# A change to a kernel

A Trainium2 kernel in Tile for eight cores. Each change is traced through the code before it is run; then its result is given, and at the end why.

## The inputs

From the reference program:

~~~python
kernel_name = 'mk_adj_resnorm_d1_adj_r2_4fe635'
_drawn_inputs = setup_float32
def setup_float32(seed: int=0):
    np.random.seed(seed)
    _w = jnp.asarray
    def _rec_inputs():
        import jax
        import jax.numpy as jnp
        _gk = jax.random.key(0)
        x = 7.22e-05 + 1 * jax.random.normal(jax.random.fold_in(_gk, 1), (32, 256, 256), jnp.float32)
        _a = jax.random.bernoulli(jax.random.fold_in(_gk, 2), 0.0625, (32, 256, 256))
        _a = jnp.logical_or(_a, jnp.swapaxes(_a, -1, -2))
        _a = jnp.logical_or(_a, jnp.eye(256, dtype=bool))
        _af = _a.astype(jnp.float32)
        _af = _af * jax.random.uniform(jax.random.fold_in(_gk, 3), (32, 256, 256), jnp.float32, 0.05, 1)
        adj = _af
        return (x, adj)
    x, adj = _rec_inputs()
    def _L0_gnn_setup():
        import jax, jax.numpy as jnp
        import numpy as np
        EMBED_DIM = 256
        NUM_HEADS = 8
        HEAD_DIM = EMBED_DIM // NUM_HEADS
        SCALE = HEAD_DIM ** (-0.5)
        B, S = (16, 512)
        key = jax.random.key(0)
        ks = jax.random.split(key, 12)
        init = lambda k, shape: jax.random.normal(k, shape, dtype=jnp.float32) * EMBED_DIM ** (-0.5)
        return {'x': jax.random.normal(ks[0], (B, S, EMBED_DIM), dtype=jnp.float32), 'adj_matrix': jax.random.uniform(ks[1], (B, S, S), dtype=jnp.float32), 'bond_matrix': jax.random.uniform(ks[2], (B, S, S), dtype=jnp.float32), 'Wq': init(ks[3], (EMBED_DIM, EMBED_DIM)), 'bq': jnp.zeros((EMBED_DIM,), jnp.float32), 'Wk': init(ks[4], (EMBED_DIM, EMBED_DIM)), 'bk': jnp.zeros((EMBED_DIM,), jnp.float32), 'Wv': init(ks[5], (EMBED_DIM, EMBED_DIM)), 'bv': jnp.zeros((EMBED_DIM,), jnp.float32), 'Wo': init(ks[6], (EMBED_DIM, EMBED_DIM)), 'bo': jnp.zeros((EMBED_DIM,), jnp.float32), 'seq_len': S}
    _L0_gnn_all = _L0_gnn_setup()
    _L0_gnn_in = {k: v for k, v in _L0_gnn_all.items() if k in ('Wq', 'bq', 'Wk', 'bk', 'Wv', 'bv', 'Wo', 'bo')}
    del _L0_gnn_all
    return {'x': x, 'adj': adj, 'L0_gnn_Wq': _L0_gnn_in['Wq'], 'L0_gnn_bq': _L0_gnn_in['bq'], 'L0_gnn_Wk': _L0_gnn_in['Wk'], 'L0_gnn_bk': _L0_gnn_in['bk'], 'L0_gnn_Wv': _L0_gnn_in['Wv'], 'L0_gnn_bv': _L0_gnn_in['bv'], 'L0_gnn_Wo': _L0_gnn_in['Wo'], 'L0_gnn_bo': _L0_gnn_in['bo']}
def setup_float32(seed=0):
    import zlib
    import numpy as np
    out = dict(_drawn_inputs(seed))
    spreads = {'L0_gnn_bq': (0.0, 0.457),
     'L0_gnn_bk': (0.0, 0.57),
     'L0_gnn_bv': (0.0, 0.1),
     'L0_gnn_bo': (0.0, 0.1)}
    factors = {}
    for name, (base, spread) in spreads.items():
        noise = np.random.default_rng([zlib.crc32(name.encode()), seed]).standard_normal(out[name].shape)
        drawn = base * np.exp(spread * noise) if base else spread * noise
        out[name] = jnp.asarray(drawn.astype(out[name].dtype))
    for name, factor in factors.items():
        out[name] = (out[name] * factor).astype(out[name].dtype)
    return out
def setup_inputs():
    return {k: jnp.asarray(v).astype(jnp.bfloat16) for k, v in setup_float32(0).items()}
~~~

## The kernel

This version passes the check below. Lines that stand in the diff are not repeated here, as marked.

~~~python
from concourse import mybir
from concourse.masks import make_identity
from concourse.replica_groups import (
    CoreAddress,
    get_dma_mask_from_physical,
    logical_to_physical_core_id,
)
BF16 = mybir.dt.bfloat16
F32 = mybir.dt.float32
AF = mybir.ActivationFunctionType
ALU = mybir.AluOpType
AX = mybir.AxisListType
POOL = mybir.EngineType.Pool
SP = mybir.EngineType.SP
B, S, E, H, D = 4, 256, 256, 8, 32
EPS = 1e-5
SCALE2 = 2.0 * D ** -0.5
CORES = ("core_a", "core_b", "hbm")
def input_shard_spec():
    return {"x": (CORES, None, None), "adj": (CORES, None, None)}
def route_to_rank0(arm):
    rank = arm.logical % 8
    me = logical_to_physical_core_id(arm.logical, 0)
    dst = logical_to_physical_core_id(arm.logical - rank, 0)
    to = CoreAddress.from_physical(dst)
    return rank, to.pnc, to.rid, get_dma_mask_from_physical(me, dst)
def arrivals_at_rank0(arm):
    dst = logical_to_physical_core_id(arm.logical, 0)
    return sum(
        get_dma_mask_from_physical(logical_to_physical_core_id(arm.logical + r, 0), dst).bit_count()
        for r in range(1, 8)
    )
def kernel(tc, ins, outs):
# ... lines 34 to 39 stand in the diff
        tc.psum_pool(name="ps_s", bufs=2) as ps_s,
        tc.psum_pool(name="ps_m", bufs=3) as ps_m,
        tc.psum_pool(name="ps_c", bufs=1) as ps_c,
    ):
        xa = const.tile([128, B, 2, 2, E], BF16, name="xa")
        wn = {k: const.tile([128, 2, E], BF16, name=f"wn_{k}") for k in "qkvo"}
# ... lines 46 to 56 stand in the diff
        qk2 = [[const.tile([128, 2, S], BF16, name=f"qk23_{i}{g}") for g in range(2)] for i in range(2)]
        xaT = [const.tile([128, 2, 2, S], BF16, name=f"xaT{b}") for b in range(2)] + [xaT2[:, i] for i in range(2)]
        qT, kT = (
            [[const.tile([128, S], BF16, name=f"qk{i}{b}{g}") for g in range(2)] for b in range(2)]
            + [[qk2[i][g][:, n] for g in range(2)] for n in range(2)]
            for i in range(2)
# ... lines 63 to 103 stand in the diff
        nc.gpsimd.memset(eps[:], EPS)
        for b in range(B):
            nc.gpsimd.memset(va[b][:, :, :, D : D + 1], 1.0)
        nc.gpsimd.memset(cent[:], -1.0 / E)
        for g in range(2):
# ... lines 109 to 114 stand in the diff
            nc.vector.tensor_copy(o, i)
        def transposes(p, src):
            for ec in range(2):
                for j in range(2):
                    nc.tensor.transpose(
                        p[:, ec, j * 128 : (j + 1) * 128], src[:, j, ec * 128 : (ec + 1) * 128], ident[:]
                    )
        def transpose4(dst, src, copy):
            p = ps_m.tile([128, 2, 256], BF16, name="pt4", tag="m")
            transposes(p, src)
            copy(dst, p[:])
        def transpose_xa(b, copy):
            p = ps_m.tile([128, 2, 2, 256], BF16, name="pt8", tag="m")
            for i in range(2):
                transposes(p[:, i], xa[:, b, i])
            copy(xaT[b][:, :], p[:])
        def transpose_w(ks, g, copy):
            p = ps_m.tile([128, len(ks), 2, 128], BF16, name="ptw", tag="m")
            for n, k in enumerate(ks):
# ... lines 134 to 141 stand in the diff
                    p, wT[which][:, ec, g * 128 : (g + 1) * 128], xaT[b][:, 0, ec], start=ec == 0, stop=ec == 1
                )
        def proj_evac(which, b, g, p, eng):
            i = "qk".index(which)
            dst = (qT, kT)[i][b][g][:, :]
            bp = bias[:, i, g : g + 1]
            if eng == "act":
                nc.scalar.activation(dst, p, AF.Identity, bias=bp)
            else:
                nc.vector.tensor_scalar(dst, p, bp, None, op0=ALU.add)
        def proj_qk_mm(which, b):
            p = ps_m.tile([128, 2, S], F32, name="pq", tag="m")
            for g in range(2):
                proj_mm(which, b, g, p[:, g])
            return p
        def proj_qk_evac(which, b, p, eng):
            for g in range(2):
                proj_evac(which, b, g, p[:, g], eng)
        def proj_qk(which, b, eng):
            proj_qk_evac(which, b, proj_qk_mm(which, b), eng)
        def proj_qk_group(b, g, engs, split):
            if split:
                p = [
                    ps_m.tile([128, S], F32, name="pq0", tag="m")[:],
                    ps_c.tile([128, S], F32, name="pk0", tag="c")[:],
                ]
            else:
                pq = ps_m.tile([128, 2, S], F32, name="pqk", tag="m")
                p = [pq[:, 0], pq[:, 1]]
            for i, k in enumerate("qk"):
# ... lines 172 to 178 stand in the diff
                for ec in range(2):
                    nc.tensor.matmul(
                        p[:], wT[which][:, ec, g * 128 : (g + 1) * 128], xaT2[:, :, 0, ec],
                        start=ec == 0, stop=ec == 1,
                    )
                nc.scalar.activation(qk2[i][g][:], p[:], AF.Identity, bias=bias[:, i, g : g + 1])
        def proj_v(b, copy):
            p = ps_m.tile([128, 2, H, D], F32, name="pv", tag="m")
            for kc in range(2):
                for ec in range(2):
                    nc.tensor.matmul(
                        p[:, kc], xaT[b][:, 0, ec, kc * 128 : (kc + 1) * 128], wT["v"][:, ec],
                        start=ec == 0, stop=ec == 1,
                    )
# ... lines 193 to 213 stand in the diff
                        g, r = divmod(2 * u + hh, 4)
                        rw = slice(32 * r, 32 * r + 32)
                        nc.tensor.matmul(
# ... lines 217 to 237 stand in the diff
                )
# ... lines 239 to 299 stand in the diff
                        o[:, i], xaT[b][:, 0, ec, j * 128 : (j + 1) * 128], cent[:, ec],
                        start=i + ec == 0, stop=False,
# ... lines 302 to 317 stand in the diff
            w = E // 2
            while w:
# ... lines 320 to 397 stand in the diff
                hold["c"] = [pv_tile(), pv_tile(alt=True)]
                for rows in ((0, 1), (2, 3)):
                    for j in range(2):
                        pv_mm(p, j, pTs[p], hold["c"][j], rows)
            def attend_norm(p):
# ... lines 403 to 416 stand in the diff
            def warmup(n):
# ... lines 418 to 484 stand in the diff
                warmup(10)
                transpose4(xaT[0][:, 0], xa[:, 0, 0], dve_copy)
                transpose_w("q", 0, act_copy)
                transpose_w("k", 0, dve_copy)
                proj_qk_group(0, 0, ("act", "dve"), True)
                transpose4(xaT[0][:, 1], xa[:, 0, 1], dve_copy)
                units = [(b, u) for b in range(B) for u in range(4)]
# ... lines 492 to 530 stand in the diff
~~~

## The check

Each version is built for the chip and then run in the instruction-level simulator with its race detector on. The run must end, and the outputs must be finite and agree with the reference within bounds. A version can fail by a data race, a semaphore race, a deadlock, NaN or inf, wrong values, a read of memory that it has not written, or a refusal by the build. The simulator fills memory that was never written with NaN and refuses most reads of bytes that still belong to an earlier tile. Tile gives a tile its slot at its first write; tiles of one tag take their slots in the order in which the code first writes them, while other ready work may be reordered; a deadlock over slots is found when the kernel is built.

## Change 1, to the kernel above

~~~diff
--- before.py
+++ after.py
@@ -34,6 +34,7 @@
     nc = tc.nc
     x, adj, out = ins["x"], ins["adj"], outs[0]
     L = B - 1
+    HALVED = (2, 3)
     with (
         tc.sbuf_pool(name="const", bufs=1) as const,
         tc.sbuf_pool(name="work", bufs=2) as work,
@@ -46,11 +47,13 @@
         wTall = const.tile([128, 4, 2, E], BF16, name="wTall")
         wT = {k: wTall[:, i] for i, k in enumerate("qkvo")}
         bias = const.tile([128, 4, 2], BF16, name="bias")
+        bvp = const.tile([128, 2], BF16, name="bvp")
         bo2 = const.tile([128, E], BF16, name="bo2")
         ones = const.tile([128, 128], BF16, name="ones")
         half = const.tile([128, 2], F32, name="half")
         eps = const.tile([128, 1], F32, name="eps")
         ident = const.tile([128, 128], BF16, name="ident")
+        perm = const.tile([128, 2, 4, 2, D], BF16, name="perm")
         cent = const.tile([128, 2, E], BF16, name="cent")
         warm = const.tile([128, 256], BF16, name="warm")
         xaT2 = const.tile([128, 2, 2, 2, S], BF16, name="xaT23")
@@ -63,41 +66,36 @@
         )
         va = [const.tile([128, 2, H, D + 1], BF16, name=f"va{b}") for b in range(B)]
         rall = const.tile([128, B, 2, H], F32, name="rall")
-        y = [const.tile([128, 2, E], BF16, name=f"y{b}") for b in range(L)]
-        ylast = [const.tile([128, E], BF16, name=f"ylast{j}") for j in range(2)]
-        land = [const.tile([128, 7, 2, E], BF16, name=f"land{b}") for b in range(L)]
-        landlast = [const.tile([128, 7, E], BF16, name=f"landlast{j}") for j in range(2)]
-        landings = [t[:] for t in land + landlast]
-        def load(i, src, b0, b1):
-            nc.sync.dma_start(
-                out=xa[:, b0:b1, i], in_=src[b0:b1].rearrange("b (j p) e -> p b j e", p=128)
-            )
+        y = [const.tile([128, 2, E], BF16, name=f"y{b}") for b in range(2)]
+        yh = {(b, j): const.tile([128, E], BF16, name=f"yh{b}{j}") for b in HALVED for j in range(2)}
+        land = [const.tile([128, 7, 2, E], BF16, name=f"land{b}") for b in range(2)]
+        landh = {(b, j): const.tile([128, 7, E], BF16, name=f"landh{b}{j}") for b in HALVED for j in range(2)}
+        landings = [t[:] for t in land] + [t[:] for t in landh.values()]
+        def load(i, src, b):
+            nc.sync.dma_start(out=xa[:, b, i], in_=src[b].rearrange("(j p) e -> p j e", p=128))
         def load_w(k):
             nc.sync.dma_start(
                 out=wn[k][:], in_=ins[f"L0_gnn_W{k}"][:, :].rearrange("(g p) e -> p g e", p=128)
             )
-        nc.scalar.preload_act_table_set("natural_log_exp_and_others")
-        nc.vector.memset(warm[:], 0.0)
-        load(0, x, 0, 1)
-        load_w("q")
-        load_w("k")
-        load(1, adj, 0, 1)
-        load_w("v")
-        load(0, x, 1, 2)
-        load(1, adj, 1, 2)
-        load_w("o")
-        load(0, x, 2, 3)
-        load(0, x, 3, 4)
-        load(1, adj, 2, 3)
-        load(1, adj, 3, 4)
         def load_bias(i):
             src = ins[f"L0_gnn_b{'qkvo'[i]}"]
             nc.gpsimd.dma_start(out=bias[:, i], in_=src[:].rearrange("(g p) -> p g", p=128))
+        nc.scalar.preload_act_table_set("natural_log_exp_and_others")
+        nc.vector.memset(warm[:], 0.0)
+        load(0, x, 0)
+        load_w("q")
+        load_w("k")
+        load(1, adj, 0)
+        load_w("v")
+        load(0, x, 1)
+        load(1, adj, 1)
+        load_w("o")
+        for b in HALVED:
+            load(0, x, b)
+            load(1, adj, b)
         make_identity(nc, ident[:])
-        load_bias(0)
-        load_bias(1)
-        load_bias(2)
-        load_bias(3)
+        for i in range(4):
+            load_bias(i)
         nc.vector.memset(ones[:], 1.0)
         nc.vector.memset(bo2[:], 0.0)
         nc.gpsimd.memset(half[:], -0.5)
@@ -109,6 +107,9 @@
             nc.gpsimd.tensor_scalar(
                 cent[:, g, g * 128 : (g + 1) * 128], ident[:], -1.0 / E, None, op0=ALU.add
             )
+        nc.gpsimd.memset(perm[:], 0.0)
+        for g in range(2):
+            nc.gpsimd.tensor_copy(perm[:, g, :, g], ident[:].rearrange("p (r d) -> p r d", d=D))
         def act_copy(o, i):
             nc.scalar.activation(o, i, AF.Copy)
         def dve_copy(o, i):
@@ -134,8 +135,7 @@
                 for ec in range(2):
                     nc.tensor.transpose(p[:, n, ec], wn[k][:, g, ec * 128 : (ec + 1) * 128], ident[:])
             i = "qkvo".index(ks[0])
-            fs = slice(g * 128, (g + 1) * 128)
-            copy(wTall[:, i : i + len(ks), :, fs], p[:])
+            copy(wTall[:, i : i + len(ks), :, g * 128 : (g + 1) * 128], p[:])
         def proj_mm(which, b, g, p):
             for ec in range(2):
                 nc.tensor.matmul(
@@ -172,7 +172,7 @@
                 proj_mm(k, b, g, p[i])
             for i, k in enumerate("qk"):
                 proj_evac(k, b, g, p[i], engs[i])
-        def proj_pair(which, eng):
+        def proj_pair(which):
             i = "qk".index(which)
             for g in range(2):
                 p = ps_m.tile([128, 2, S], F32, name="pq2", tag="m")
@@ -193,21 +193,31 @@
             copy(va[b][:, :, :, 0:D], p[:])
         def prep_out(copy):
             p = ps_m.tile([128, 2, E], F32, name="pw", tag="m")
-            for fc in range(2):
+            for a in range(2):
+                for g in range(2):
+                    rows = wn["o"][:, g].rearrange("p (G r d) -> p r G d", G=2, d=D)
+                    nc.tensor.matmul(
+                        p[:, a], rows[:, 2 * a : 2 * a + 2], cent[:, g], start=g == 0, stop=g == 1
+                    )
+            copy(wT["o"], p[:])
+        def prep_bias_rows():
+            p = ps_m.tile([128, 2], F32, name="pbv", tag="m")
+            for a in range(2):
                 for g in range(2):
                     nc.tensor.matmul(
-                        p[:, fc], wn["o"][:, g, fc * 128 : (fc + 1) * 128], cent[:, g], start=g == 0, stop=g == 1
-                    )
-            copy(wT["o"], p[:])
+                        p[:, a : a + 1], perm[:, g, 2 * a : 2 * a + 2].rearrange("p r G d -> p (r G d)"),
+                        bias[:, 2, g : g + 1], start=g == 0, stop=g == 1,
+                    )
+            act_copy(bvp[:], p[:])
         def prep_bias():
             p = ps_m.tile([1, E], F32, name="pb", tag="m")
-            for g in range(2):
-                nc.tensor.matmul(p[:], bias[:, 2, g : g + 1], wT["o"][:, g], start=g == 0, stop=False)
+            for a in range(2):
+                nc.tensor.matmul(p[:], bvp[:, a : a + 1], wT["o"][:, a], start=a == 0, stop=False)
             for g in range(2):
                 nc.tensor.matmul(p[:], bias[:, 3, g : g + 1], cent[:, g], start=False, stop=g == 1)
             act_copy(bo2[0:1, :], p[:])
         def unit_mm(b, u):
-            if b < L:
+            if b not in HALVED:
                 s = ps_s.tile([128, 2, 2, S], F32, name="s", tag="s")
                 for kc in range(2):
                     for hh in range(2):
@@ -217,21 +227,24 @@
                             s[:, hh, kc], kT[b][g][rw, kc * 128 : (kc + 1) * 128], qT[b][g][rw, :],
                             start=True, stop=True,
                         )
-            else:
-                j, a = divmod(u, 2)
-                s = ps_s.tile([128, 2, 2, 2, 128], F32, name="s2", tag="s")
-                for g in range(2):
-                    for kc in range(2):
-                        for rr in range(2):
-                            r = 2 * a + rr
-                            rw = slice(32 * r, 32 * r + 32)
-                            nc.tensor.matmul(
-                                s[:, rr, g, kc], kT[b][g][rw, kc * 128 : (kc + 1) * 128],
-                                qT[b][g][rw, j * 128 : (j + 1) * 128], start=True, stop=True,
-                            )
+                return s
+            j, a = divmod(u, 2)
+            s = ps_s.tile([128, 2, 2, 2, 128], F32, name="s2", tag="s")
+            for g in range(2):
+                for kc in range(2):
+                    for rr in range(2):
+                        r = 2 * a + rr
+                        rw = slice(32 * r, 32 * r + 32)
+                        nc.tensor.matmul(
+                            s[:, rr, g, kc], kT[b][g][rw, kc * 128 : (kc + 1) * 128],
+                            qT[b][g][rw, j * 128 : (j + 1) * 128], start=True, stop=True,
+                        )
             return s
+        def parts(b, u):
+            n = 2 if (b, u) == (L, 3) else 4
+            return [slice(i, i + n) for i in range(0, 4, n)]
         def unit_mult(b, u, s):
-            if b < L:
+            if b not in HALVED:
                 m = work.tile([128, 2, 2, S], BF16, name="m", tag="sm", bufs=4)
                 nc.vector.tensor_tensor(
                     m[:], s[:], xaT[b][:, 1].unsqueeze(1).to_broadcast([128, 2, 2, S]), op=ALU.mult
@@ -239,61 +252,66 @@
                 return m
             j, a = divmod(u, 2)
             m = work.tile([128, 4, 2, 128], BF16, name="m2", tag="sm", bufs=4)
-            n = 2 if u == 3 else 4
-            for i in range(0, 4, n):
+            for i in parts(b, u):
+                n = i.stop - i.start
                 nc.vector.tensor_tensor(
-                    m[:, i : i + n], s[:].rearrange("p r g k q -> p (r g) k q")[:, i : i + n],
+                    m[:, i], s[:].rearrange("p r g k q -> p (r g) k q")[:, i],
                     xaT[b][:, 1, :, j * 128 : (j + 1) * 128].unsqueeze(1).to_broadcast([128, n, 2, 128]),
                     op=ALU.mult,
                 )
             return m
         def unit_exp(b, u, m, pT):
-            if b < L:
+            if b not in HALVED:
                 nc.scalar.activation(pT[:, 2 * u : 2 * u + 2], m[:], AF.Exp, scale=SCALE2)
                 return
             j, a = divmod(u, 2)
-            n = 2 if u == 3 else 4
-            for i in range(0, 4, n):
+            for i in parts(b, u):
                 nc.scalar.activation(
-                    pT[:, j, 4 * a + i : 4 * a + i + n], m[:, i : i + n], AF.Exp, scale=SCALE2
-                )
-        def pv_tile(alt=False):
+                    pT[:, j, 4 * a + i.start : 4 * a + i.stop], m[:, i], AF.Exp, scale=SCALE2
+                )
+        def pv_tile(alt=False, n=H):
             if alt:
-                return ps_m.tile([128, H, D + 1], F32, name="cm", tag="m")
-            return ps_c.tile([128, H, D + 1], F32, name="c", tag="c")
+                return ps_m.tile([128, n, D + 1], F32, name="cm", tag="m")
+            return ps_c.tile([128, n, D + 1], F32, name="c", tag="c")
         def flat(c):
             return c[:].rearrange("p h d -> p (h d)")[:, 0:256]
-        def pv_mm(b, j, pT, c, rows):
+        def pv_mm(b, j, pT, c, rows, base=0):
             for r in rows:
                 for g in range(2):
                     h = 4 * g + r
                     for kc in range(2):
-                        lhs = pT[:, h, kc, j * 128 : (j + 1) * 128] if b < L else pT[:, j, 2 * r + g, kc]
-                        nc.tensor.matmul(c[:, h], lhs, va[b][:, kc, h], start=kc == 0, stop=kc == 1)
-        def pv_norm(b, js, cs, outs):
-            for j, c in zip(js, cs):
-                nc.vector.reciprocal(rall[:, b, j].unsqueeze(2), c[:, :, D : D + 1])
-            for j, c, o in zip(js, cs, outs):
+                        if b in HALVED:
+                            lhs = pT[:, j, 2 * r + g, kc]
+                        else:
+                            lhs = pT[:, h, kc, j * 128 : (j + 1) * 128]
+                        nc.tensor.matmul(
+                            c[:, 2 * r + g - base], lhs, va[b][:, kc, h], start=kc == 0, stop=kc == 1
+                        )
+        def pv_norm(b, js, cs, outs, base=0):
+            n = cs[0].shape[1]
+            rs = [rall[:, b, j, base : base + n].unsqueeze(2) for j in js]
+            for r, c in zip(rs, cs):
+                nc.vector.reciprocal(r, c[:, :, D : D + 1])
+            for r, c, o in zip(rs, cs, outs):
                 nc.vector.tensor_tensor(
-                    o.rearrange("p (h d) -> p h d", d=D), c[:, :, 0:D],
-                    rall[:, b, j].unsqueeze(2).to_broadcast([128, H, D]), op=ALU.mult,
-                )
-        def ctx_T(js, cns, copy):
-            n = 128 * len(js)
-            pt = ps_m.tile([128, 2, n], BF16, name="pt", tag="m")
-            for i in range(len(js)):
-                for g in range(2):
+                    o.rearrange("p (h d) -> p h d", d=D), c[:, :, 0:D], r.to_broadcast([128, n, D]), op=ALU.mult
+                )
+        def ctx_T(cns, blocks, copy):
+            n = 128 * len(cns)
+            pt = ps_m.tile([128, len(blocks), n], BF16, name="pt", tag="m")
+            for i, cn in enumerate(cns):
+                for k, a in enumerate(blocks):
                     nc.tensor.transpose(
-                        pt[:, g, i * 128 : (i + 1) * 128], cns[i][:, g * 128 : (g + 1) * 128], ident[:]
-                    )
-            cT = work.tile([128, 2, n], BF16, name="cT", tag="cT")
+                        pt[:, k, i * 128 : (i + 1) * 128], cn[:, a * 128 : (a + 1) * 128], ident[:]
+                    )
+            cT = work.tile([128, len(blocks), n], BF16, name="cT", tag="cT", bufs=3)
             copy(cT[:], pt[:])
             return cT
-        def out_res(b, js):
-            if b < L:
+        def out_res(b, js, late=False):
+            if late:
+                o = ps_s.tile([128, 4, E], F32, name="ol", tag="s")[:, 0 : len(js)]
+            else:
                 o = ps_m.tile([128, len(js), E], F32, name="o", tag="m")
-            else:
-                o = ps_s.tile([128, 4, E], F32, name="ol", tag="s")[:, 0 : len(js)]
             for i, j in enumerate(js):
                 for ec in range(2):
                     nc.tensor.matmul(
@@ -302,16 +320,35 @@
                     )
                 nc.tensor.matmul(o[:, i], ones[:], bo2[:], start=False, stop=False)
             return o
-        def out_ctx(o, cT):
-            for i in range(o.shape[1]):
-                for g in range(2):
+        def out_ctx(o, cT, blocks=(0, 1), last=True):
+            n = o.shape[1]
+            for i in range(n):
+                for k, a in enumerate(blocks):
                     nc.tensor.matmul(
-                        o[:, i], cT[:, g, i * 128 : (i + 1) * 128], wT["o"][:, g],
-                        start=False, stop=g == 1 and i == o.shape[1] - 1,
-                    )
-        def norm_pool(b, o):
+                        o[:, i], cT[:, k, i * 128 : (i + 1) * 128], wT["o"][:, a],
+                        start=False, stop=last and k == len(blocks) - 1 and i == n - 1,
+                    )
+        def rstd_pool(ss):
+            n = ss.shape[1]
+            nc.gpsimd.tensor_scalar(ss[:], ss[:], 1.0 / E, EPS, op0=ALU.mult, op1=ALU.add)
+            nc.gpsimd.tensor_tensor(ss[:], ss[:], half[:, 0:n], op=ALU.pow)
+        def stats_act(o):
+            n = o.shape[1]
+            sq = work.tile([128, E], F32, name="sqa", tag="sqa")
+            ss = work.tile([128, n], F32, name="ssa", tag="ssa", bufs=4)
+            for j in range(n):
+                nc.scalar.activation(sq[:], o[:, j], AF.Square, accum_out=ss[:, j : j + 1])
+            return ss
+        def scale_pool(b, oc, ss):
+            nc.gpsimd.tensor_tensor(
+                y[b][:], oc[:], ss[:].unsqueeze(2).to_broadcast([128, 2, E]), op=ALU.mult
+            )
+        def evac_out(o):
             oc = work.tile([128, 2, E], F32, name="oc", tag="oc")
             act_copy(oc[:], o[:])
+            return oc
+        def norm_pool(b, o):
+            oc = evac_out(o)
             sq = work.tile([128, 2, E], F32, name="sq", tag="sq")
             ss = work.tile([128, 2], F32, name="ss", tag="ss")
             nc.gpsimd.tensor_tensor(sq[:], oc[:], oc[:], op=ALU.mult)
@@ -320,78 +357,58 @@
                 dst = sq[:, :, 0:w] if w > 1 else ss[:].unsqueeze(2)
                 nc.gpsimd.tensor_tensor(dst, sq[:, :, 0:w], sq[:, :, w : 2 * w], op=ALU.add)
                 w //= 2
-            nc.gpsimd.tensor_scalar(ss[:], ss[:], 1.0 / E, EPS, op0=ALU.mult, op1=ALU.add)
-            nc.gpsimd.tensor_tensor(ss[:], ss[:], half[:], op=ALU.pow)
-            nc.gpsimd.tensor_tensor(
-                y[b][:], oc[:], ss[:].unsqueeze(2).to_broadcast([128, 2, E]), op=ALU.mult
-            )
-        def stats_act(b, o):
-            sq = work.tile([128, E], F32, name="sqa", tag="sqa")
-            ss = work.tile([128, 2], F32, name="ssa", tag="ssa")
-            for j in range(2):
-                nc.scalar.activation(sq[:], o[:, j], AF.Square, accum_out=ss[:, j : j + 1])
-            nc.gpsimd.tensor_scalar(ss[:], ss[:], 1.0 / E, EPS, op0=ALU.mult, op1=ALU.add)
-            nc.gpsimd.tensor_tensor(ss[:], ss[:], half[:], op=ALU.pow)
-            return ss
+            rstd_pool(ss)
+            scale_pool(b, oc, ss)
         def norm_mixed(b, o):
-            oc = work.tile([128, 2, E], F32, name="oc", tag="oc")
-            ss = stats_act(b, o)
-            act_copy(oc[:], o[:])
-            nc.gpsimd.tensor_tensor(
-                y[b][:], oc[:], ss[:].unsqueeze(2).to_broadcast([128, 2, E]), op=ALU.mult
-            )
-        def scale_act(b, o, ss):
-            for j in range(2):
-                nc.scalar.activation(y[b][:, j], o[:, j], AF.Copy, scale=ss[:, j : j + 1])
+            ss = stats_act(o)
+            rstd_pool(ss)
+            scale_pool(b, evac_out(o), ss)
+        def rstd_act(ss, scale):
+            nc.scalar.activation(ss, ss, AF.Ln, scale=scale, bias=eps[:])
+            nc.scalar.activation(ss, ss, AF.Exp, scale=-0.5)
         def stats_dve(o):
             st = work.tile([128, 6], F32, name="st", tag="st")
             mv = work.tile([128, 2], F32, name="mv", tag="mv")
             nc.vector.bn_stats(st[:], o)
             nc.vector.bn_aggr(mv[:], st[:])
-            nc.scalar.activation(mv[:, 1:2], mv[:, 1:2], AF.Ln, bias=eps[:])
-            nc.scalar.activation(mv[:, 1:2], mv[:, 1:2], AF.Exp, scale=-0.5)
             return mv
-        def scale_dve(o, mv, dst):
-            nc.vector.tensor_scalar(dst, o, mv[:, 0:1], mv[:, 1:2], op0=ALU.subtract, op1=ALU.mult)
-        def norm_act(o, dst):
-            sq = work.tile([128, E], F32, name="sql", tag="sqa")
-            ss = work.tile([128, 1], F32, name="ssl", tag="ssl")
-            nc.scalar.activation(sq[:], o, AF.Square, accum_out=ss[:])
-            nc.scalar.activation(ss[:], ss[:], AF.Ln, scale=1.0 / E, bias=eps[:])
-            nc.scalar.activation(ss[:], ss[:], AF.Exp, scale=-0.5)
-            nc.scalar.activation(dst, o, AF.Copy, scale=ss[:])
-        with tc.collective(
-            replica_groups=[list(range(8))], shared_outs=landings, sems=B + 1
-        ) as cc:
-            waited = []
-            def ship(sem, src, mine, slot, landing, theirs):
+        with tc.collective(replica_groups=[list(range(8))], shared_outs=landings, sems=8) as cc:
+            ships = []
+            out_bj = out.rearrange("(r b) (j p) e -> b j p r e", b=B, p=128)
+            def ship(src, mine, landing, theirs):
+                sem = len(ships)
+                own = sem >= 4
                 for arm in tc.SwitchCoreId([POOL, SP], n=128):
                     rank, pnc, rid, mask = route_to_rank0(arm)
                     if rank:
                         cc.remote_dma(
-                            slot(rank - 1), src, remote_sem=cc.sems[sem],
+                            landing[:, rank - 1], src, remote_sem=cc.sems[sem],
                             pid=pnc, routing_id=rid, dma_engine_mask=mask,
+                            local_sem=cc.sems[sem + 2] if own else None,
                         )
+                        if sem == 5:
+                            for n in range(2):
+                                cc.wait_inc(
+                                    cc.sems[6 + n], mask.bit_count(),
+                                    acquire_for_writing=[yh[L, n][:]], block_collective=True,
+                                )
                     else:
-                        if not waited:
+                        if not ships:
                             cc.wait_entry_barrier(synchronizes=landings)
                         nc.sync.dma_start(out=mine, in_=src)
-                        cc.wait_inc(cc.sems[sem], arrivals_at_rank0(arm), acquire=[landing])
+                        cc.wait_inc(cc.sems[sem], arrivals_at_rank0(arm), acquire=[landing[:]])
                         for dst, part in theirs:
                             nc.sync.dma_start(out=dst, in_=part)
-                waited.append(1)
-            out_bj = out.rearrange("(r b) (j p) e -> b j p r e", b=B, p=128)
+                ships.append(1)
             def ship_batch(b):
                 ship(
-                    b, y[b][:], out[b].rearrange("(j p) e -> p j e", p=128),
-                    lambda r: land[b][:, r], land[b][:],
+                    y[b][:], out[b].rearrange("(j p) e -> p j e", p=128), land[b],
                     [(out_bj[b, j][:, 1:8], land[b][:, :, j]) for j in range(2)],
                 )
-            def ship_last(j):
+            def ship_half(b, j):
                 ship(
-                    L + j, ylast[j][:], out[L, j * 128 : (j + 1) * 128],
-                    lambda r: landlast[j][:, r], landlast[j][:],
-                    [(out_bj[L, j][:, 1:8], landlast[j][:])],
+                    yh[b, j][:], out[b, j * 128 : (j + 1) * 128], landh[b, j],
+                    [(out_bj[b, j][:, 1:8], landh[b, j][:])],
                 )
             pTs, cns, hold = {}, {}, {}
             def attend_pv(p):
@@ -403,14 +420,30 @@
                 cns[p] = work.tile([128, 2, E], BF16, name="cn", tag="cn")
                 pv_norm(p, range(2), hold["c"], [cns[p][:, 0], cns[p][:, 1]])
             def attend_T(p, copy):
-                hold[p] = ctx_T((0, 1), [cns[p][:, 0], cns[p][:, 1]], copy)
+                hold["cT", p] = ctx_T([cns[p][:, 0], cns[p][:, 1]], (0, 1), copy)
             def attend_out(p, norm):
-                out_ctx(hold["o", p], hold[p])
+                out_ctx(hold["o", p], hold["cT", p])
                 norm(p, hold["o", p])
                 ship_batch(p)
-            def last_cn(j):
-                cns[L, j] = work.tile([128, E], BF16, name="cnl", tag="cnl")
-                return cns[L, j][:]
+            def half_cn(b, j):
+                cns[b, j] = work.tile([128, E], BF16, name="cnh", tag="cnh", bufs=3)
+                return cns[b, j][:]
+            def half_pv(b, j, alt=False):
+                hold["c", b, j] = pv_tile(alt)
+                pv_mm(b, j, pTs[b], hold["c", b, j], range(4))
+            def half_norm(b, j):
+                pv_norm(b, (j,), (hold["c", b, j],), (half_cn(b, j),))
+            def half_out(b, j, late=False):
+                hold["o", b, j] = out_res(b, (j,), late)
+            def half_T(b, j, copy):
+                hold["cT", b, j] = ctx_T([cns[b, j][:]], (0, 1), copy)
+            def half_scale(b, j, ss, eng):
+                o = hold["o", b, j][:, 0]
+                if eng == "act":
+                    nc.scalar.activation(yh[b, j][:], o, AF.Copy, scale=ss)
+                else:
+                    nc.vector.tensor_scalar(yh[b, j][:], o, ss, None, op0=ALU.mult)
+                ship_half(b, j)
             def dummies(dst, n):
                 for _ in range(n):
                     nc.tensor.matmul(dst, warm[:, 0:128], warm[:], start=True, stop=True)
@@ -418,67 +451,70 @@
                 wp = ps_m.tile([128, 256], F32, name="wp", tag="m")
                 dummies(wp[:], n)
             def before(b, u):
-                p = b - 1
-                if 0 < b < L and u == 2:
-                    attend_pv(p)
-                if b == 0 and u == 3:
+                if (b, u) == (0, 3):
                     proj_qk_evac("k", 1, hold["k1"], "dve")
                     prep_out(dve_copy)
+                if (b, u) == (1, 2):
+                    attend_pv(0)
+                if (b, u) == (2, 1):
+                    attend_pv(1)
             def side(b, u):
-                p = b - 1
-                if b == 0:
-                    if u == 0:
-                        transpose_w("qk", 1, act_copy)
-                        transpose_xa(1, dve_copy)
-                        proj_qk_group(0, 1, ("act", "act"), False)
-                    if u == 1:
-                        transpose4(wT["v"], wn["v"], act_copy)
-                        proj_qk("q", 1, "act")
-                    if u == 2:
-                        hold["k1"] = proj_qk_mm("k", 1)
-                        proj_v(0, act_copy)
-                    if u == 3:
-                        transpose_xa(2, dve_copy)
-                elif b == 1:
-                    if u == 0:
-                        transpose_xa(3, dve_copy)
-                        proj_v(1, act_copy)
-                        prep_bias()
-                    if u == 1:
-                        proj_pair("q", "act")
-                    if u == 2:
-                        proj_pair("k", "act")
-                        attend_norm(p)
-                    if u == 3:
-                        attend_T(p, dve_copy)
-                        proj_v(2, act_copy)
-                elif b == 2:
-                    if u == 0:
-                        hold["o", p - 1] = out_res(p - 1, (0, 1))
-                        attend_out(p - 1, norm_mixed)
-                    if u == 1:
-                        proj_v(3, act_copy)
-                    if u == 2:
-                        attend_norm(p)
-                    if u == 3:
-                        attend_T(p, dve_copy)
-                        hold["o", p] = out_res(p, (0, 1))
-                else:
-                    if u == 0:
-                        attend_out(p - 1, norm_mixed)
-                        attend_pv(p)
-                        attend_norm(p)
-                    if u == 1:
-                        attend_T(p, dve_copy)
-                        hold["o", p] = out_res(p, (0, 1))
-                        out_ctx(hold["o", p], hold[p])
-                    if u == 2:
-                        hold["ss"] = stats_act(p, hold["o", p])
-                        hold["c0"] = pv_tile()
-                        dummies(flat(hold["c0"]), 2)
-                        pv_mm(L, 0, pTs[L], hold["c0"], range(4))
-                    if u == 3:
-                        pass
+                at = (b, u)
+                if at == (0, 0):
+                    transpose_w("qk", 1, act_copy)
+                    transpose_xa(1, dve_copy)
+                    proj_qk_group(0, 1, ("act", "act"), False)
+                if at == (0, 1):
+                    transpose4(wT["v"], wn["v"], act_copy)
+                    proj_qk("q", 1, "act")
+                if at == (0, 2):
+                    hold["k1"] = proj_qk_mm("k", 1)
+                    proj_v(0, act_copy)
+                if at == (0, 3):
+                    transpose_xa(2, dve_copy)
+                    transpose_xa(3, dve_copy)
+                if at == (1, 0):
+                    proj_pair("q")
+                    proj_v(1, dve_copy)
+                if at == (1, 1):
+                    proj_pair("k")
+                if at == (1, 2):
+                    attend_norm(0)
+                    prep_bias_rows()
+                if at == (1, 3):
+                    attend_T(0, dve_copy)
+                    proj_v(2, act_copy)
+                    prep_bias()
+                if at == (2, 0):
+                    hold["o", 0] = out_res(0, (0, 1))
+                    attend_out(0, norm_pool)
+                if at == (2, 1):
+                    attend_norm(1)
+                    proj_v(3, act_copy)
+                if at == (2, 2):
+                    attend_T(1, dve_copy)
+                    hold["o", 1] = out_res(1, (0, 1))
+                if at == (2, 3):
+                    half_pv(2, 0)
+                    attend_out(1, norm_mixed)
+                    half_norm(2, 0)
+                if at == (3, 0):
+                    half_T(2, 0, dve_copy)
+                    half_out(2, 0)
+                    out_ctx(hold["o", 2, 0], hold["cT", 2, 0])
+                    half_pv(2, 1)
+                    half_norm(2, 1)
+                    hold["ss", 0] = stats_act(hold["o", 2, 0])
+                    rstd_pool(hold["ss", 0])
+                if at == (3, 1):
+                    half_T(2, 1, dve_copy)
+                    half_out(2, 1)
+                    out_ctx(hold["o", 2, 1], hold["cT", 2, 1])
+                if at == (3, 2):
+                    hold["ss", 1] = stats_act(hold["o", 2, 1])
+                    rstd_pool(hold["ss", 1])
+                    half_scale(2, 0, hold["ss", 0][:], "dve")
+                    half_pv(L, 0)
             with tc.manual_schedule(
                 engines={mybir.EngineType.PE, mybir.EngineType.DVE, mybir.EngineType.Activation}
             ):
@@ -492,39 +528,34 @@
                 s_next = unit_mm(0, 0)
                 for i, (b, u) in enumerate(units):
                     if u == 0:
-                        if b < L:
-                            pTs[b] = work.tile([128, H, 2, S], BF16, name="pT", tag="pT")
-                        else:
-                            pTs[b] = work.tile([128, 2, H, 2, 128], BF16, name="pT2", tag="pT")
+                        shape = [128, 2, H, 2, 128] if b in HALVED else [128, H, 2, S]
+                        pTs[b] = work.tile(shape, BF16, name="pT", tag="pT")
                     m = unit_mult(b, u, s_next)
                     before(b, u)
                     if i + 1 < len(units):
                         s_next = unit_mm(*units[i + 1])
                     side(b, u)
                     unit_exp(b, u, m, pTs[b])
-                o = [out_res(L, (0,))]
-                pv_norm(L, (0,), (hold["c0"],), (last_cn(0),))
-                nc.vector.tensor_scalar(
-                    y[L - 1][:, 0], hold["o", L - 1][:, 0], hold["ss"][:, 0:1], None, op0=ALU.mult
-                )
-                c = pv_tile()
-                dummies(flat(c), 2)
-                pv_mm(L, 1, pTs[L], c, (0, 1))
-                o.append(out_res(L, (1,)))
-                T0 = ctx_T((0,), [cns[L, 0][:]], dve_copy)
-                pv_mm(L, 1, pTs[L], c, (2, 3))
-                pv_norm(L, (1,), (c,), (last_cn(1),))
-                nc.scalar.activation(
-                    y[L - 1][:, 1], hold["o", L - 1][:, 1], AF.Copy, scale=hold["ss"][:, 1:2]
-                )
-                ship_batch(L - 1)
-                out_ctx(o[0], T0)
-                wp = ps_m.tile([128, 256], F32, name="wp", tag="m")
-                dummies(wp[:], 1)
-                st0 = stats_dve(o[0][:, 0])
-                T1 = ctx_T((1,), [cns[L, 1][:]], dve_copy)
-                out_ctx(o[1], T1)
-                scale_dve(o[0][:, 0], st0, ylast[0][:])
-                ship_last(0)
-                norm_act(o[1][:, 0], ylast[1][:])
-                ship_last(1)
+                half_norm(L, 0)
+                half_out(L, 0, late=True)
+                half_scale(2, 1, hold["ss", 1][:], "dve")
+                half_T(L, 0, dve_copy)
+                ca = pv_tile(n=4)
+                pv_mm(L, 1, pTs[L], ca, (0, 1))
+                cn1 = half_cn(L, 1)
+                pv_norm(L, (1,), (ca,), (cn1[:, 0:128],))
+                half_out(L, 1, late=True)
+                out_ctx(hold["o", L, 0], hold["cT", L, 0])
+                cT1a = ctx_T([cn1], (0,), dve_copy)
+                cb = pv_tile(alt=True, n=4)
+                pv_mm(L, 1, pTs[L], cb, (2, 3), base=4)
+                out_ctx(hold["o", L, 1], cT1a, (0,), last=False)
+                pv_norm(L, (1,), (cb,), (cn1[:, 128:256],), base=4)
+                mv = stats_dve(hold["o", L, 0][:, 0])
+                cT1b = ctx_T([cn1], (1,), dve_copy)
+                out_ctx(hold["o", L, 1], cT1b, (1,))
+                rstd_act(mv[:, 1:2], 1.0)
+                half_scale(L, 0, mv[:, 1:2], "dve")
+                ss = stats_act(hold["o", L, 1])
+                rstd_act(ss[:], 1.0 / E)
+                half_scale(L, 1, ss[:], "act")
~~~

### Trace

1. Hunks in order.
 - `HALVED = (2, 3)`; new tiles `bvp`, `perm`; `y`/`land` for b 0,1; `yh`/`landh` per (b, j) for b 2,3.
 - Loads are split per batch; `perm` is built on GpSimd.
 - `prep_out` emits permuted rows; `prep_bias_rows` is new; `prep_bias` uses `bvp`.
 - `unit_mm`, `unit_mult`, `unit_exp` take the half layout for b 2 and 3.
 - `pv_mm` writes head slot `2 * r + g - base`; `pv_norm`, `ctx_T`, `out_ctx` take partial heads and blocks.
 - The norm helpers are split up. `ship` numbers its semaphores; 8 exist, with `local_sem` for ships 4 and 5.
 - The side schedule and the tail are rewritten; tags m, c, s, cT, cnh, ssa are affected.

2. Head order. Does the permuted context meet the right rows of Wo? Head h = 4g + r lands in slot 2r + g, so a context column is (r, g, d). `rows` is `"p (G r d) -> p r G d"`; `rows[:, 2a:2a+2]` has 2·2·32 = 128 columns in (r, G, d) order for r = 2a, 2a+1. Block a of `wT["o"]` holds exactly those columns, and `out_ctx` pairs `cn[:, a*128...]` with `wT["o"][:, a]`. Batches 0 and 1 use the same slot order with `lhs = pT[:, h, kc, ...]` and `va[b][:, kc, h]`. The values agree. The stationary operand has three free dims (steps 32, 128, 1 along the partition). The partition comes from dim 0 alone, which is what the Trainium skill's SBUF page requires; it does not say how many free dims the builder takes for this operand, so a small doubt stays.

3. Bias rows. `perm[:, g, :, g]` is set to the identity viewed as (r, d), the rest is 0 from the memset before it. Column (r, G, d) of the sum over g is then bv[128G + 32r + d], the order of step 2. `p` is [128, 2] in one bank; the a = 0 chain is complete before the a = 1 chain clears the bits, so its sum is safe. `bvp` is written at (1,2) and read by `prep_bias` at (1,3); `bo2[0:1]` is written there, before `out_res(0)` at (2,0).

4. Half layout. For b = 2, u = 3: j = 1, a = 1; `s[:, rr, g, kc]` flattens to 2rr + g, exp writes `pT[:, 1, 4:8]`, and slot 2r + g with r = 2 + rr is 4 + 2rr + g. `parts(2, 3)` is one slice; `parts(3, 3)` gives 0:2 and 2:4. Do different row tiles write one bank together? The rr index spans 2·2·128·4 = 2048 bytes, one bank each, and r = 2a + rr, so each bank sees one row tile per unit; the slot's next unit comes after the multiply that frees it.

5. Are the operands ready? q and k of 2 and 3 come from `proj_pair` at (1,0) and (1,1); the first `unit_mm(2, 0)` is issued at (1,3). `proj_pair` reads `xaT2` filled by both `transpose_xa` calls at (0,3). V of 1, 2, 3 is made at (1,0), (1,3), (2,1); first use is at (2,1), (2,3), (3,2). `half_pv(2, 0)` at (2,3) needs exps u = 0,1; `half_pv(2, 1)` at (3,0) follows the exp of (2,3); `half_pv(L, 0)` at (3,2) follows (3,1). In the tail, rows (0,1) of j = 1 read slots 0..3 from u = 2, rows (2,3) read 4..7 from u = 3. All are written first.

6. Tag m, three slots, one bank each. Can the engine order on PE, DVE and Activation lock? At (0,2) `k1` is held with `pv` beside it; it is evacuated before `prep_out`. At (1,2) and (2,1) one alternate context tile is held and normalised in the same side call. From (2,2) `o1` is held until `evac_out` at (2,3). At (3,0) `o` of (2,0) is held to (3,2); at (3,1) `pt` is copied out, then `o` of (2,1) is held to the tail: two held, one free. `half_scale(2, 0)` at (3,2) frees one; nothing of tag m is requested at (3,2) or (3,3). In the tail `half_scale(2, 1)` precedes `pt`; `cb` and the two `pt` tiles fit. No cycle.

7. Other tags. c: each `pv_tile` follows the norm of its predecessor; `ca` follows `half_norm(L, 0)`. s: `ol` for (L,0) and (L,1) replace s(3,2) and s(3,3), both already multiplied. pT: the tile of 2 needs that of 0, last read at (1,2); that of 3 needs 1, last read at (2,1). cnh: the fourth tile follows the last read of (2,0). cT with 3: the seventh needs (L,0)'s, read by `out_ctx` before it. ssa: four uses, four buffers. PSUM stays 4 + 3 + 1 = 8 banks.

8. Tail accumulation. `out_res` starts each `ol` with start at i + ec = 0 only; `out_ctx(..., (0,), last=False)` then `(1,)` continue the chain without a clear, and its bank holds nothing else. `cn1[:, 0:128]` is normalised before block 0 is transposed, `128:256` before block 1; `rall` uses base 0 and 4. On DVE the order is norm a, copy 1a, norm b, statistics, copy 1b, scale, and PE produces in that order.

9. Normalisation. (L,0) no longer subtracts the mean. `cent` is I − 1/E, with 255/256 and −1/256 exact in bf16, and x, Wo and bo all pass through it, so the mean is near 0; the other batches never subtracted it. `rstd_act(mv[:, 1:2], 1.0)` takes variance + eps, `rstd_act(ss[:], 1.0 / E)` the sum of squares over E. `half[:, 0:n]` matches n = 1 and 2. GpSimd gets SBUF tiles only, among them `oc`, `ss`, `half`.

10. Ships. The calls are batch 0, batch 1, (2,0), (2,1), (3,0), (3,1): semaphores 0 to 5. `local_sem` is `cc.sems[6]` and `[7]` for 4 and 5, waited by the sender at ship 5 with `mask.bit_count()`. Do two ships share a count? Each index has one incrementing transfer per core, and rank 0 sums seven arrivals on indices 0..5 only. Rank 0 waits on senders, but past the entry barrier senders wait on nothing from rank 0, so GpSimd held at a wait on rank 0 cannot make a ring. How the library counts a local completion is not printed; `mask.bit_count()` mirrors the remote count per engine.

11. Landings. `landing[:, rank - 1]` is [128, 2, E] or [128, E], as `src`; `out_bj[b, j][:, 1:8]` is [p, 7, e] against `landh` [128, 7, E]. Landing bytes: 2·7168 + 4·3584 = 28672, unchanged; `perm` adds 1024.

12. Weighing: no fault was found. The riskiest new access is the split accumulation with permuted rows, closed by `rows[:, 2 * a : 2 * a + 2]` matching `2 * r + g - base`. Left open are the local-semaphore waits and the multi-dim stationary operand. The forecast is a pass.

Verdict before the run: it passes the check (chance of passing: 77 in 100).

### Result

The version was refused by the build.

~~~text
AssertionError: matmul: the stationary operand (lhsT) lowers to [[512, 128], [32, 2], [128, 2], [1, 32]], which must be a [K, M] pattern with exactly one free dimension (got 4 dims including the partition dim); slice or rearrange lhsT so its free dims merge (the compiler back end: "RHS AP can only have one free dimension")
~~~

## Why change 1 failed

Another version passed the same check. Against the failing version:

~~~diff
--- before.py
+++ after.py
@@ -53,6 +53,7 @@
         half = const.tile([128, 2], F32, name="half")
         eps = const.tile([128, 1], F32, name="eps")
         ident = const.tile([128, 128], BF16, name="ident")
+        wop = const.tile([128, 2, E], BF16, name="wop")
         perm = const.tile([128, 2, 4, 2, D], BF16, name="perm")
         cent = const.tile([128, 2, E], BF16, name="cent")
         warm = const.tile([128, 256], BF16, name="warm")
@@ -107,6 +108,11 @@
             nc.gpsimd.tensor_scalar(
                 cent[:, g, g * 128 : (g + 1) * 128], ident[:], -1.0 / E, None, op0=ALU.add
             )
+        for g in range(2):
+            nc.gpsimd.tensor_copy(
+                wop[:, g].rearrange("p (r G d) -> p r G d", G=2, d=D),
+                wn["o"][:, g].rearrange("p (G r d) -> p r G d", G=2, d=D),
+            )
         nc.gpsimd.memset(perm[:], 0.0)
         for g in range(2):
             nc.gpsimd.tensor_copy(perm[:, g, :, g], ident[:].rearrange("p (r d) -> p r d", d=D))
@@ -195,9 +201,8 @@
             p = ps_m.tile([128, 2, E], F32, name="pw", tag="m")
             for a in range(2):
                 for g in range(2):
-                    rows = wn["o"][:, g].rearrange("p (G r d) -> p r G d", G=2, d=D)
                     nc.tensor.matmul(
-                        p[:, a], rows[:, 2 * a : 2 * a + 2], cent[:, g], start=g == 0, stop=g == 1
+                        p[:, a], wop[:, g, a * 128 : (a + 1) * 128], cent[:, g], start=g == 0, stop=g == 1
                     )
             copy(wT["o"], p[:])
         def prep_bias_rows():
~~~

The fault is in `prep_out`. `rows = wn["o"][:, g].rearrange("p (G r d) -> p r G d", G=2, d=D)` only reorders a view, and `rows[:, 2 * a : 2 * a + 2]` goes to the matmul as its stationary operand. One partition of `wn["o"]` holds 2·256 = 512 elements, so the pattern is [512, 128] for the partition, then r with step 32 and count 2, G with step 128 and count 2, and d with step 1 and count 32. This is the list in the message.

Two neighbouring free dims with nonzero steps, as here, merge when the outer step equals the inner step times the inner count. For G over d, 128 is not 32; for r over G, 32 is not 256. Three free dims remain, and the builder allows exactly one. That rule comes from the message.

In the repair, `wop` is a new tile. The `nc.gpsimd.tensor_copy` loop stores the columns in (r, G, d) order, using multi-dim patterns on a copy rather than on a stationary operand. `wop[:, g, a * 128 : (a + 1) * 128]` is then 128 contiguous elements, one free dim. Dtype and column order are unchanged, so the repair cures the cause.

On a chip. The build refuses this version, so no program exists and nothing reaches a chip.

The trace in hindsight. Step 2 reached the operand. It wrote down its three free dims and their steps, then let the matter rest with "so a small doubt stays", as if the SBUF page's partition rule nearly settled it. That rule says where an operand's partitions come from. The merge arithmetic of 128 against 32 was never done, and step 12 repeated the doubt without weighing it.

The printed code gave a contrast: the set-up code first copies a permutation into `perm`, so that in `prep_bias_rows` the view `"p r G d -> p (r G d)"` is contiguous and merges, while `rows` cannot be merged that way.

Other steps were wrong too, though none of them caused the refusal. Step 1 says that the loads are split per batch, but every old call already loaded one batch, as in `load(0, x, 0, 1)`; only the order of the loads of batches 2 and 3 changed. Step 6 says that the alternate context tile is held and normalised in one side call, but `attend_pv` makes it in `before` and `attend_norm` normalises it in `side`. Step 8 says that PE produces in the DVE's order, but the `out_ctx` of (L, 0), which the statistics read, is issued before the transposes of copy 1a; this order is harmless. Step 7 says the seventh cT tile waits for (L, 0)'s; with `bufs=3` it takes the slot of the fourth, that of (2, 1), read by `out_ctx` at (3, 1). Step 10 speaks of GpSimd held at a wait on rank 0, but a default `cc.wait_inc` holds no engine; only the two with `block_collective=True` run as Pool waits.

To carry over. When a change feeds a rearranged slice to a plain matmul (not DoubleRow) as its stationary operand, write out its [step, count] pairs and check that all free dims merge into one. As a stationary operand of a plain matmul (not DoubleRow), a permuted view that does not merge is refused as it stands; copying it into a contiguous tile first, as the repair does, cures that.
